# A change to a kernel

A Trainium2 kernel in raw Bass. Each change is traced through the code before it is run; then its result is given, and at the end why.

## The inputs

From the reference program:

~~~python
kernel_name = 'mk_seq_postln_d4_jaxref_r8_20bae8'
~~~

The reference program's inputs, by name, type and shape:

~~~text
L0_attn_x: float32 [4, 512, 128]
L0_attn_Wq: float32 [1024, 128]
L0_attn_Wk: float32 [1024, 128]
L0_attn_Wv: float32 [1024, 128]
L0_attn_Wa: float32 [1024, 128]
L0_attn_ba: float32 [1024]
L0_attn_Wb: float32 [16, 128]
L0_attn_bb: float32 [16]
L0_attn_Wg: float32 [1024, 128]
L0_attn_Wo: float32 [128, 1024]
L0_attn_qcw: float32 [1024, 1, 4]
L0_attn_qcb: float32 [1024]
L0_attn_kcw: float32 [1024, 1, 4]
L0_attn_kcb: float32 [1024]
L0_attn_vcw: float32 [1024, 1, 4]
L0_attn_vcb: float32 [1024]
L0_attn_ln_w: float32 [64]
L0_attn_ln_b: float32 [64]
L0_ffn_w1_w: float32 [512, 128]
L0_ffn_w1_s: float32 [512]
L0_ffn_w2_w: float32 [512, 128]
L0_ffn_w2_s: float32 [512]
L0_ffn_h1_w: float32 [512, 512]
L0_ffn_h1_s: float32 [512]
L0_ffn_h2_w: float32 [512, 512]
L0_ffn_h2_s: float32 [512]
L0_ffn_w3_w: float32 [128, 512]
L0_ffn_w3_s: float32 [128]
L1_attn_Wq: float32 [128, 128]
L1_attn_bq: float32 [128]
L1_attn_Wk: float32 [128, 128]
L1_attn_bk: float32 [128]
L1_attn_Wv: float32 [128, 128]
L1_attn_bv: float32 [128]
L1_attn_Wo: float32 [128, 128]
L1_attn_bo: float32 [128]
L1_attn_Wpk: float32 [128, 128]
L1_attn_bpk: float32 [128]
L1_attn_Wpq: float32 [128, 128]
L1_attn_bpq: float32 [128]
L1_attn_rel_emb: float32 [128, 128]
L1_ffn_t_emb: float32 [4, 128]
L1_ffn_sw1: float32 [128, 256]
L1_ffn_sb1: float32 [256]
L1_ffn_sw3: float32 [128, 256]
L1_ffn_sb3: float32 [256]
L1_ffn_sw2: float32 [256, 128]
L1_ffn_sb2: float32 [128]
L1_ffn_w1: float32 [8, 128, 128]
L1_ffn_b1: float32 [8, 128]
L1_ffn_w2: float32 [8, 128, 128]
L1_ffn_b2: float32 [8, 128]
L2_attn_time_maa_x: float32 [1, 1, 128]
L2_attn_time_maa_w: float32 [1, 1, 128]
L2_attn_time_maa_k: float32 [1, 1, 128]
L2_attn_time_maa_v: float32 [1, 1, 128]
L2_attn_time_maa_r: float32 [1, 1, 128]
L2_attn_time_maa_w1: float32 [128, 128]
L2_attn_time_maa_w2: float32 [4, 32, 128]
L2_attn_time_decay: float32 [1, 1, 128]
L2_attn_time_decay_w1: float32 [128, 64]
L2_attn_time_decay_w2: float32 [64, 128]
L2_attn_time_faaaa: float32 [8, 16]
L2_attn_W_r: float32 [128, 128]
L2_attn_W_k: float32 [128, 128]
L2_attn_W_v: float32 [128, 128]
L2_attn_W_o: float32 [128, 128]
L2_attn_ln_g: float32 [128]
L2_attn_ln_b: float32 [128]
L2_ffn_W: float32 [128, 128]
L2_ffn_b: float32 [128]
L2_ffn_V_r: float32 [128, 32]
L2_ffn_C: float32 [128, 32]
L3_attn_wq: float32 [128, 128]
L3_attn_wk: float32 [128, 128]
L3_attn_wv: float32 [128, 128]
L3_ffn_Ws1: float32 [128, 512]
L3_ffn_bs1: float32 [512]
L3_ffn_Ws2: float32 [256, 128]
L3_ffn_bs2: float32 [128]
L3_ffn_We1: float32 [12, 128, 768]
L3_ffn_be1: float32 [12, 768]
L3_ffn_We2: float32 [12, 384, 128]
L3_ffn_be2: float32 [12, 128]
L3_ffn_Wr: float32 [128, 12]
L3_ffn_br: float32 [12]
~~~

## The kernel

This version passes the check below. Parts that the changes do not touch are left out, as marked.

~~~python
import itertools
from contextlib import ExitStack
import numpy as np
import concourse.bass as bass
from concourse import mybir
F32 = mybir.dt.float32
BF16 = mybir.dt.bfloat16
ALU = mybir.AluOpType
ACT = mybir.ActivationFunctionType
AXX = mybir.AxisListType.X
P = 128
B, T = 4, 512
N = B * T
PAD = 3
TAIL = 64
EPS = 1e-5
class Chip:
    def __init__(self, nc, ctx, dram):
        self.nc, self.ctx, self.dram = nc, ctx, dram
        self.X = self.sb("X", [P, B, PAD + T + TAIL])
        self.R = self.sb("R", [P, B, T])
        self.ones_mean = self.sb("ones_mean", [P, P])
        self.ident = self.sb("ident", [P, P])
        self.eps = self.sb("eps", [P, 1])
        self.ps = ctx.enter_context(nc.psum_tensor("ps", [P, 8, 512], F32))
        self.norms = 0
        self.past = self.sem("past")
        self.pool_blanks = self.vector_blanks = None
    def sb(self, name, shape, ctx=None):
        return (ctx or self.ctx).enter_context(self.nc.sbuf_tensor(name, shape, F32))
    def sem(self, name):
        return self.ctx.enter_context(self.nc.semaphore(name))
    def block(self, ctx):
        return ctx.enter_context(self.nc.Block())
def load_start(c):
    loaded = c.sem("start_loaded")
    zeroed = c.sem("start_zeroed")
    with ExitStack() as ctx:
        block = c.block(ctx)
        @block.sync
        def _(eng):
            eng.wait_ge(zeroed, 1)
            for b in range(B):
                eng.dma_start(c.X[:, b, PAD:PAD + T], c.dram["xT"][:, b, :]).then_inc(loaded, 16)
            eng.dma_start(c.ident[:, :], c.dram["identity"]).then_inc(loaded, 16)
            eng.wait_ge(loaded, 16 * (B + 1))
        @block.vector
        def _(eng):
            eng.memset(c.X[:, :, PAD + T:], 0.0)
            eng.memset(c.X[:, :, 0:PAD], 0.0).then_inc(zeroed, 1)
            eng.memset(c.ones_mean[:, :], 1.0 / P)
            eng.memset(c.eps[:, :], EPS)
def layernorm(c, loads):
    base = B * c.norms
# ... lines 55 to 62 stand in the diff
        block = c.block(ctx)
        @block.sync
        def _(eng):
            for sem, pairs in loads:
                load_all(eng, sem, pairs)
        @block.tensor
        def _(eng):
            for b in range(B):
                eng.matmul(c.ps[:, b, :], c.ones_mean[:, :], c.R[:, b, :], start=True, stop=True).then_inc(mean, 1)
            for b in range(B):
                eng.wait_ge(squared, base + b + 1)
                eng.matmul(c.ps[:, 4 + b, :], c.ones_mean[:, :], Q[:, b, :], start=True, stop=True).then_inc(var, 1)
        @block.vector
        def _(eng):
# ... lines 77 to 100 stand in the diff
                pool_blanks(eng)
def store_end(c):
    stored = c.sem("stored")
    with ExitStack() as ctx:
        block = c.block(ctx)
        @block.sync
        def _(eng):
            for b in range(B):
                eng.dma_start(c.dram["outT"][:, b, :], c.X[:, b, PAD:PAD + T]).then_inc(stored, 16)
            eng.wait_ge(stored, 16 * B)
def load_all(eng, sem, pairs):
    for dst, src in pairs:
        eng.dma_start(dst, src).then_inc(sem, 16)
    return 16 * len(pairs)
def ternary_ffn(c):
    d = c.dram
    H = 512
    HT = H // P
    loaded, tiles = c.sem("tf_loaded"), c.sem("tf_tiles")
    act_done, dve_done = c.sem("tf_act_done"), c.sem("tf_dve_done")
    ORDER = (0, 1, 3, 2)
    tile, acts, dves = {}, {}, {}
    for b in range(B):
        for m in ORDER:
            if m == 3 and b:
                tile["out", b - 1] = len(tile) + 1
                dves["out", b - 1] = len(dves) + 1
            for side in range(2):
                tile["first", b, m, side] = len(tile) + 1
            acts["silu", b, m] = len(acts) + 1
            dves["gated", b, m] = len(dves) + 1
        for layer in range(2):
            for m in range(HT):
                tile["hidden", b, layer, m] = len(tile) + 1
                acts["gelu", b, layer, m] = len(acts) + 1
    tile["out", B - 1] = len(tile) + 1
    SPAN, ROW = 64, 256
    c.bands = [[c.nc.dram_tensor(f"da_bands{i}{j}", (UNITS * P * ROW,), F32, kind="Internal").ap() for j in range(2)] for i in range(2)]
    with ExitStack() as ctx:
        w1 = c.sb("tf_w1", [P, H], ctx)
        w2 = c.sb("tf_w2", [P, H], ctx)
        h1 = c.sb("tf_h1", [P, HT, H], ctx)
        h2 = c.sb("tf_h2", [P, HT, H], ctx)
        w3 = c.sb("tf_w3", [P, HT, P], ctx)
        s = c.sb("tf_s", [P, 4 * HT + 1], ctx)
        G = c.sb("tf_G", [P, HT, T], ctx)
        H1 = c.sb("tf_H1", [P, HT, T], ctx)
        H2 = c.sb("tf_H2", [P, HT, T], ctx)
        H3 = c.sb("tf_H3", [P, HT, T], ctx)
        pairs = [(w1[:, :], d["tf_w1"]), (w2[:, :], d["tf_w2"]), (s[:, :], d["tf_s"]), (h1[:, :, :], d["tf_h1"]),
                 (h2[:, :, :], d["tf_h2"]), (w3[:, :, :], d["tf_w3"])]
        yield [(loaded, pairs)]
        block = c.block(ctx)
        @block.sync
        def _(eng):
            eng.wait_ge(loaded, 16 * len(pairs))
            blank = c.X[:, 0, PAD + T:PAD + T + SPAN].unsqueeze(1).to_broadcast([P, UNITS, SPAN])
            for pair in c.bands:
                for side, buf in enumerate(pair):
                    dst = bass.AP(buf.tensor, buf.offset + (ROW - SPAN) * side, [[ROW, P], [P * ROW, UNITS], [1, SPAN]])
                    eng.dma_start(dst, blank).then_inc(loaded, 16)
            eng.wait_ge(loaded, 16 * (len(pairs) + 4))
        @block.tensor
        def _(eng):
            def first(b, m):
                cols = slice(m * P, (m + 1) * P)
                for side, w in enumerate((w1, w2)):
                    eng.matmul(c.ps[:, 2 * m + side, :], w[:, cols], c.X[:, b, PAD:PAD + T], start=True, stop=True).then_inc(tiles, 1)
            def hidden(b, layer, w, hid, ks):
                for i, k in enumerate(ks):
                    if layer == 0:
                        eng.wait_ge(dve_done, dves["gated", b, ks[max(i, 1)]])
                    else:
                        eng.wait_ge(act_done, acts["gelu", b, 0, k])
                    for m in range(HT):
                        mm = eng.matmul(c.ps[:, 4 * layer + m, :], w[:, k, m * P:(m + 1) * P], hid[:, k, :], start=i == 0, stop=i == HT - 1)
                        if i == HT - 1:
                            mm.then_inc(tiles, 1)
            def last(b):
                eng.wait_ge(act_done, acts["gelu", b, 1, HT - 1])
# ... lines 181 to 195 left out
        def _(eng):
            eng.wait_ge(loaded, 16 * len(pairs))
            for b in range(B):
                for m in ORDER:
                    eng.wait_ge(tiles, tile["first", b, m, 0])
                    eng.activation(G[:, m, :], c.ps[:, 2 * m, :], ACT.Silu, scale=s[:, m:m + 1]).then_inc(act_done, 1)
                for layer, out in enumerate((H2, H3)):
                    for m in range(HT):
                        eng.wait_ge(tiles, tile["hidden", b, layer, m])
                        k = (2 + layer) * HT + m
                        eng.activation(out[:, m, :], c.ps[:, 4 * layer + m, :], ACT.Gelu, scale=s[:, k:k + 1])\
# ... lines 207 to 223 left out
def hashed_ffn(c):
    d = c.dram
    E, HS = 8, 2
# ... lines 227 to 232 left out
    with ExitStack() as ctx:
# ... lines 234 to 239 left out
        bias = c.sb("hf_bias", [P, 2 * HS + 1 + 2 * E], ctx)
# ... lines 241 to 245 left out
        pairs = [(sw1[:, :], d["hf_sw1"]), (sw3[:, :], d["hf_sw3"]), (sw2[:, :, :], d["hf_sw2"]), (w1[:, :, :], d["hf_w1"]),
                 (w2[:, :, :], d["hf_w2"]), (bias[:, :], d["hf_bias"])]
# ... lines 248 to 280 left out
        def _(eng):
            eng.wait_ge(loaded, 16 * len(pairs))
            for b in range(B):
                for m in range(HS):
                    eng.wait_ge(tiles, 4 * b + 2 * m + 1)
                    eng.activation(G[:, b, m, :], c.ps[:, 4 * (b % 2) + 2 * m, :], ACT.Silu,
                                   bias=bias[:, m:m + 1]).then_inc(silus, 1)
            for r in range(E):
                for j, e in enumerate((first[r], second[r])):
                    n = 2 * r + j
                    eng.wait_ge(tiles, 4 * B + n + 1)
                    eng.activation(EH[:, r, j, :], c.ps[:, n % 8, 0:B * C], ACT.Gelu,
                                   bias=bias[:, B1 + e:B1 + e + 1]).then_inc(gelus, 1)
            eng.wait_ge(prepared, 1)
            for r in range(E):
                eng.wait_ge(outs, r + 1)
                eng.activation(O[:, r, :], c.ps[:, r, 0:B * C], ACT.Identity, scale=0.25,
                               bias=b_out[:, 2 * E + r:2 * E + r + 1]).then_inc(scaled, 1)
        @block.vector
        def _(eng):
            eng.wait_ge(loaded, 16 * len(pairs))
            for b in range(B):
                for m in range(HS):
                    eng.wait_ge(tiles, 4 * b + 2 * m + 2)
                    eng.wait_ge(silus, HS * b + m + 1)
                    eng.scalar_tensor_tensor(SH[:, m, b, :], c.ps[:, 4 * (b % 2) + 2 * m + 1, :],
                                             bias[:, HS + m:HS + m + 1], G[:, b, m, :], ALU.add, ALU.mult)\
                       .then_inc(gated, 1)
            for r in range(E):
                eng.tensor_tensor(b_out[:, r:r + 1], bias[:, B2 + first[r]:B2 + first[r] + 1],
                                  bias[:, B2 + second[r]:B2 + second[r] + 1], ALU.add).then_inc(chain, 1)
            eng.tensor_scalar(b_out[:, E:2 * E], bias[:, SB2:SB2 + 1].to_broadcast([P, E]), 0.5, None, ALU.mult).then_inc(chain, 1)
# ... lines 313 to 321 left out
def lowrank_ffn(c):
# ... lines 323 to 325 left out
    with ExitStack() as ctx:
# ... lines 327 to 329 left out
        bias = c.sb("lf_b", [P, 1], ctx)
        M = c.sb("lf_M", [P, P], ctx)
        pairs = [(W[:, :], d["lf_W"]), (V[:, :], d["lf_V"]), (C[:, :], d["lf_C"]), (bias[:, :], d["lf_b"])]
# ... lines 333 to 342 left out
        def _(eng):
# ... lines 344 to 346 left out
            for b in range(B):
                eng.wait_ge(tiles, b + 1)
                eng.scalar_tensor_tensor(c.R[:, b, :], c.ps[:, 1 + b, :], bias[:, 0:1], c.X[:, b, PAD:PAD + T],
                                         ALU.add, ALU.add)
def routed_ffn(c):
    d = c.dram
    E, HR, HS = 12, 3, 2
# ... lines 354 to 359 left out
    names = ("loaded", "experts_loaded", "logits", "chain", "gap", "sigmoids", "x_turned", "x_copied", "prefixes", "weights_turned",
             "weights_copied", "blank", "filled", "marked", "scattered", "fetched", "firsts", "seconds", "gelus", "acts", "base",
# ... lines 362 to 365 left out
    with ExitStack() as ctx:
# ... lines 367 to 373 left out
        bias = c.sb("rf_bias", [P, E * 2 * HR + 2 * HS + 1], ctx)
# ... lines 375 to 418 left out
        pairs = [(Wr[:, :], d["rf_Wr"]), (br[:, :], d["rf_br"]), (order[:, :], d["rf_order"]), (marks[:, :], d["rf_marks"]),
                 (below[:, :], d["rf_below"]), (going_on[:, :], d["rf_going_on"]), (limits[:, :], d["rf_limits"]),
                 (numbers[:, :], d["rf_numbers"]), (experts[:, :], d["rf_experts"]),
                 (be2[:, :], d["rf_be2"]), (bias[:, :], d["rf_bias"]), (Ws1[:, :, :], d["rf_Ws1"]), (Ws2[:, :, :], d["rf_Ws2"])]
# ... lines 423 to 425 left out
        ps = c.ps
# ... lines 427 to 465 left out
        def _(eng):
# ... lines 467 to 473 left out
            def shared_second(b):
                if b:
                    eng.wait_ge(s["base"], b)
# ... lines 477 to 534 left out
            eng.wait_ge(s["base"], B)
# ... lines 536 to 554 left out
        def _(eng):
            def shares(k):
                eng.activation(XT[:, k, :, P + 1], part[:, 0, :], ACT.Sigmoid, scale=(2 * k - 1) / TAU).then_inc(s["sigmoids"], 1)
# ... lines 558 to 569 left out
            for b in range(B):
                for m in range(HS):
# ... lines 572 to 574 left out
                    eng.activation(GS[:, b % 2, m, :], ps[:, 2 + m, :], ACT.Gelu, bias=bias[:, BS + HS + m:BS + HS + m + 1])\
                       .then_inc(s["gelus"], 1)
            def gelu(j):
# ... lines 578 to 580 left out
                for m in range(HR):
                    ins = eng.activation(G[:, j % 2, m, :], ps[:, 2 + j % 2, m * P:(m + 1) * P], ACT.Gelu, bias=offset[:, j, HR + m:HR + m + 1])
# ... lines 583 to 585 left out
            for j in range(SLOTS):
# ... lines 587 to 589 left out
                eng.activation(Y[:, j, :], ps[:, 6 + j % 2, 0:P], ACT.Copy, scale=XS[:, j, P + 1:ROW]).then_inc(s["kept"], 1)
        @block.vector
        def _(eng):
# ... lines 593 to 649 left out
            for b in range(B):
                for m in range(HS):
# ... lines 652 to 655 left out
                    eng.scalar_tensor_tensor(AS[:, b % 2, m, :], ps[:, 4 + m, :], bias[:, BS + m:BS + m + 1], GS[:, b % 2, m, :],
                                             ALU.add, ALU.mult).then_inc(s["acts"], 1)
                if b:
                    eng.wait_ge(s["seconds"], b)
                    eng.scalar_tensor_tensor(c.R[:, b - 1, :], ps[:, 6, :], bias[:, BS2:BS2 + 1], c.X[:, b - 1, PAD:PAD + T],
                                             ALU.add, ALU.add).then_inc(s["base"], 1)
            eng.wait_ge(s["seconds"], B)
            eng.scalar_tensor_tensor(c.R[:, B - 1, :], ps[:, 6, :], bias[:, BS2:BS2 + 1], c.X[:, B - 1, PAD:PAD + T],
                                     ALU.add, ALU.add).then_inc(s["base"], 1)
            step(eng.tensor_tensor(passed[:, :, :], owner[:, :].unsqueeze(2).to_broadcast(per_slot),
                                   experts[:, :].unsqueeze(1).to_broadcast(per_slot), ALU.is_equal))
            own_bias = bias[:, 0:E * 2 * HR].rearrange("p (m e) -> p m e", e=E)
# ... lines 668 to 698 left out
            eng.wait_ge(s["base"], B)
# ... lines 700 to 702 left out
def rwkv_attention(c):
    d = c.dram
    HS = 16
# ... lines 706 to 711 left out
    with ExitStack() as ctx:
# ... lines 713 to 735 left out
        Q = c.sb("rw_Q", [P, 2, T], ctx)
# ... lines 737 to 741 left out
        centred = rS[:, 0, :]
# ... lines 743 to 747 left out
        def _(eng):
# ... lines 749 to 780 left out
            def mean(b):
                eng.wait_ge(yo, 2 * b + 1)
                eng.matmul(TAIL, c.ones_mean[:, :], Y[:, :], start=True, stop=True).then_inc(ym, 1)
            def variance(b):
                eng.wait_ge(ys, b + 1)
                eng.matmul(TAIL, c.ones_mean[:, :], Q[:, 0, :], start=True, stop=True).then_inc(yv, 1)
# ... lines 787 to 793 left out
            for b in range(B):
                states(b)
                mean(b)
                if b + 1 < B:
                    tokens_mixed(b + 1)
                variance(b)
# ... lines 800 to 805 left out
        def _(eng):
# ... lines 807 to 809 left out
            def decays(b):
# ... lines 811 to 817 left out
                eng.activation(we[:, :], c.ps[:, 7, :], ACT.Exp, bias=maa[:, 5:6]).then_inc(act_done, 1)
                eng.wait_ge(act_done, b * ACTS + 4)
                eng.activation(wd[:, :], we[:, :], ACT.Exp, scale=-1.0).then_inc(act_done, 1)
            def square(b):
                eng.wait_ge(yc, b + 1)
                eng.activation(Q[:, 0, :], centred, ACT.Square).then_inc(ys, 1)
            def deviation(b):
                eng.wait_ge(yv, b + 1)
                eng.activation(Q[:, 1, :], TAIL, ACT.Ln, bias=c.eps[:, 0:1]).then_inc(yl, 1)
                eng.wait_ge(yl, 2 * b + 1)
                eng.activation(Q[:, 1, :], Q[:, 1, :], ACT.Exp, scale=-0.5).then_inc(yl, 1)
# ... lines 829 to 831 left out
            for b in range(B):
                square(b)
# ... lines 834 to 847 left out
        def _(eng):
# ... lines 849 to 883 left out
            def centre(b):
                eng.wait_ge(ym, b + 1)
                eng.wait_ge(yo, 2 * b + 1)
                eng.tensor_tensor(centred, Y[:, :], TAIL, ALU.subtract).then_inc(yc, 1)
            def norm(b):
                eng.wait_ge(yl, 2 * b + 2)
                eng.wait_ge(yc, b + 1)
                eng.scalar_tensor_tensor(own[:, :], centred, maa[:, 7:8], Q[:, 1, :], ALU.mult, ALU.mult).then_inc(yn, 1)
# ... lines 892 to 922 left out
DH = P // HEADS
QUAD = 4
GROUPS = HEADS // QUAD
QT = T // P
UNITS = QT * QUAD
def rotary_attention(c):
# ... lines 929 to 944 left out
    with ExitStack() as ctx:
# ... lines 946 to 961 left out
        ps = c.ps
# ... lines 963 to 1122 left out
        def _(eng):
# ... lines 1124 to 1147 left out
            def exponential(m, v):
# ... lines 1149 to 1152 left out
                eng.activation(PT[:, k % 2, h, :], ps[:, tscore_bank(UNITS * m + v), :], ACT.Exp).then_inc(s["exps"], 1)
# ... lines 1154 to 1263 left out
def relative_attention(c):
# ... lines 1265 to 1286 left out
    scale = (DH * 3) ** -0.5
# ... lines 1288 to 1298 left out
    with ExitStack() as ctx:
        W = c.sb("da_W", [P, 3, P], ctx)
        place = c.sb("da_place", [P, GROUPS, P], ctx)
        bias = c.sb("da_bias", [P, 4], ctx)
# ... lines 1303 to 1309 left out
        pairs = [(Wp, d["da_Wp"]), (rel, d["da_rel"]), (bias[:, :], d["da_bias"]), (W[:, :, :], d["da_W"]), (heads[:, :], d["da_heads"]),
                 (bv[:, :], d["da_bv"]), (bo[:, :], d["da_bo"]), (place[:, :, :], d["da_place"])]
        AT = bf16("da_AT", [P, HEADS, BAND], ctx)
        Q = bf16("da_Q", [P, 2, GROUPS, QUAD, T], ctx)
        K = bf16("da_K", [P, GROUPS, QUAD, T], ctx)
        QL, QU = Q[:, 0, :, :, :], Q[:, 1, :, :, :]
# ... lines 1316 to 1329 left out
        c.pool_blanks, c.vector_blanks = relative_pool_blanks, relative_vector_blanks
# ... lines 1331 to 1364 left out
        ps = c.ps
# ... lines 1366 to 1647 left out
        def _(eng):
# ... lines 1649 to 1653 left out
            def keep_steps(b):
# ... lines 1655 to 1658 left out
                eng.activation(step, src, ACT.Identity, bias=jump[:, 0:1])
                eng.activation(step_split[:, 0, :], src, ACT.Identity, bias=jump[:, 0:1]).then_inc(s["cast"], 1)
# ... lines 1661 to 1670 left out
            def exponential(U):
# ... lines 1672 to 1677 left out
                eng.activation(E[:, U % 2, :], ps[:, score_bank(U), :], ACT.Exp, bias=top[:, u:u + 1],
# ... lines 1679 to 1768 left out
        def _(eng):
# ... lines 1770 to 1775 left out
            def queries(b):
# ... lines 1777 to 1779 left out
                eng.tensor_scalar(F[:, QUERIES, :], ps[:, prepared_bank(b, 0), :], ends[:, 0:1], scale, ALU.add, ALU.mult).then_inc(s["sided"], 1)
            def keys(b):
                eng.wait_ge(s["projected"], projections(b, 2))
                eng.tensor_scalar(F[:, KEYS, :], ps[:, prepared_bank(b, 1), :], bias[:, Wk:Wk + 1], None, ALU.add).then_inc(s["sided"], 1)
# ... lines 1784 to 1834 left out
            table(eng.tensor_tensor(pkq[:, :, :], ps[:, 5, 0:2 * P].rearrange("p (k x) -> p k x", k=2),
                                    bias[:, PK:PQ + 1].unsqueeze(2).to_broadcast([P, 2, P]), ALU.add))
# ... lines 1837 to 1840 left out
            table(eng.tensor_tensor(ends[:, 0:1], bias[:, Wq:Wq + 1], pq_low, ALU.add))
            table(eng.tensor_scalar(chosen[:, :], heads[:, :], pq_low, -scale, ALU.mult, ALU.mult))
            table(eng.tensor_scalar(A_table[:, 0:P], pk, pk_low, None, ALU.subtract))
            table(eng.tensor_scalar(A_table[:, P:], pk_up.to_broadcast([P, BAND - P]), pk_low, None, ALU.subtract))
            table(eng.tensor_scalar(B_table[:, 0:SPAN + 1], pq_up.to_broadcast([P, SPAN + 1]), pq_low, scale, ALU.subtract, ALU.mult))
# ... lines 1846 to 1851 left out
            table(eng.tensor_scalar(B_table[:, SPAN + 1:], pq[:, 0:P - 1], pq_low, scale, ALU.subtract, ALU.mult))
# ... lines 1853 to 1889 left out
def delta_attention(c):
    d = c.dram
    M = 8
    CP = 32
# ... lines 1894 to 1896 left out
    NP = B * M
    DK = 64
# ... lines 1899 to 1905 left out
    names = ("loaded", "staged_k", "staged_q", "staged_v", "prepared", "beta_ps", "beta", "proj", "evac", "kq", "g", "gt", "kt", "ktc",
             "chain", "y", "w", "t", "wc", "upd", "decayed", "state", "o", "centred", "gate_ps",
             "gate", "var", "log", "scaled", "normed", "wo", "wo_copied", "transposed", "prefix", "prep", "whole",
             "abc", "begun", "halves", "laid")
    s = {n: c.nc.alloc_semaphore(name="dl_" + n) for n in names}
    with ExitStack() as ctx:
# ... lines 1912 to 1952 left out
        Q = c.sb("dl_Q", [P, CP * NP], ctx)
# ... lines 1954 to 1965 left out
        ps = c.ps
# ... lines 1967 to 2005 left out
        def _(eng):
# ... lines 2007 to 2104 left out
            def centre(n):
# ... lines 2106 to 2110 left out
                mm.then_inc(s["centred"], 1)
# ... lines 2112 to 2116 left out
            def variance(n):
                eng.wait_ge(s["gate"], n + 1)
                for k in range(2):
                    mm = eng.matmul(ps[:, 6 + k, :], sums[:, 0, :], Q[:, k * 512:(k + 1) * 512], start=True, stop=True)
                mm.then_inc(s["var"], 1)
# ... lines 2122 to 2128 left out
            def one_pass(n, first):
# ... lines 2130 to 2136 left out
                if not first:
                    variance(n - 1)
                project(n + 1, 2, AV, False)
                eng.wait_ge(s["evac"], (n + 1) * PROJ + AV)
                if not first:
                    eng.wait_ge(s["log"], 2 * n - 1)
# ... lines 2143 to 2177 left out
            variance(NC - 1)
            out(NC - 1)
        @block.scalar
        def _(eng):
            scale = float(DK) ** -0.5
            def evacuate(m, first, last):
                for i in range(first, last):
                    w, half = ORDER[i], i % 2
                    eng.wait_ge(s["proj"], m * PROJ + i + 1)
                    for r in range(4 * half, 4 * half + 4):
# ... lines 2188 to 2195 left out
                        ins = eng.activation(dst, src, ACT.Sigmoid if w == A else ACT.Silu, bias=vec[:, w * M + r:w * M + r + 1])
                    ins.then_inc(s["evac"], 1)
            def scaled_keys(m):
                eng.wait_ge(s["evac"], m * PROJ + 6)
                for e in range(2):
                    span = slice(e * CH, (e + 1) * CH)
                    eng.activation(kqN[:, :, span, 0], kc[:, e, :, :], ACT.Copy, scale=scale)
                    ins = eng.activation(kkN[:, :, :, span], kc[:, e, :, :].unsqueeze(2).to_broadcast([P, NP, 2, CH]), ACT.Copy, scale=scale)
                ins.then_inc(s["kq"], 1)
            def later_products(m):
                eng.wait_ge(s["g"], 2 * m + 2)
                for n in range(GR):
                    ins = eng.activation(GX[:, :, :, n, :], later_ps[:, :: -1 if n % 2 else 1, :, n, :], ACT.Copy, scale=parity[:, 2 + n:3 + n])
                ins.then_inc(s["ktc"], 1)
            def keys_across(n):
                for e in range(2):
                    eng.wait_ge(s["kt"], 2 * n + e + 1)
                    for k in range(2):
                        eng.activation(KT[:, e, k, :, :], ps[:, e, :].rearrange("p (g x) -> p g x", x=P), ACT.Copy, scale=parity[:, k:k + 1])\
                           .then_inc(s["ktc"], 1)
            def centre(n):
                eng.wait_ge(s["centred"], n + 1)
                for k in range(2):
                    eng.activation(Q[:, k * 512:(k + 1) * 512], centred_ps[:, k * 512:(k + 1) * 512], ACT.Square)
# ... lines 2220 to 2225 left out
            def deviation(n):
                eng.wait_ge(s["var"], n + 1)
                for k in range(2):
                    ins = eng.activation(Q[:, k * 512:(k + 1) * 512], ps[:, 6 + k, :], ACT.Ln, bias=c.eps[:, 0:1])
                ins.then_inc(s["log"], 1)
                eng.wait_ge(s["log"], 2 * n + 1)
                eng.activation(Q[:, :], Q[:, :], ACT.Exp, scale=-0.5).then_inc(s["log"], 1)
# ... lines 2233 to 2243 left out
            def lay_out(m, e):
# ... lines 2245 to 2248 left out
                for sign in range(2):
                    eng.activation(beta_now[:, sign, :], half_of(beta, m, e), ACT.Copy, scale=1.0 - 2.0 * sign).then_inc(s["laid"], 1)
                eng.wait_ge(s["transposed"], 3 * at - 1)
                eng.wait_ge(s["laid"], 4 * at - 9)
                for t in range(CH):
                    ins = eng.activation(bv[:, e, :, t], values[:, t, :], ACT.Copy, scale=beta_now[:, 0, t:t + 1])
                ins.then_inc(s["laid"], 1)
            def scale_decays(m, e):
                at = 2 * m + e + 1
                eng.wait_ge(s["transposed"], 3 * at)
                for t in range(CH):
                    ins = eng.activation(FB[:, e, :, t // SB, t % SB], F[:, e, :, t // SB, t % SB], ACT.Copy, scale=beta_now[:, 1, t:t + 1])
# ... lines 2261 to 2290 left out
            eng.activation(beta[:, 0:T], ps[:, 7, :], ACT.Sigmoid, bias=vec[:, BB:BB + 1]).then_inc(s["beta"], 1)
# ... lines 2292 to 2303 left out
        def _(eng):
            LINKS = 1 + 3 * SB - 1
# ... lines 2306 to 2378 left out
            def steps(n, e, u):
                base = (4 * n + 2 * e + u) * (LINKS + 1) + 1
# ... lines 2381 to 2386 left out
                def settled():
                    eng.wait_ge(s["chain"], base + count[0])
# ... lines 2389 to 2413 left out
            def end(n, e, first):
                j = 2 * n + e
                if e == 0 and not first:
                    eng.wait_ge(s["centred"], n)
# ... lines 2418 to 2425 left out
            def norm(n):
                eng.wait_ge(s["log"], 2 * n + 2)
                eng.scalar_tensor_tensor(D[:, :], centred_ps, vec[:, LW:LW + 1], Q[:, :], ALU.mult, ALU.mult).then_inc(s["scaled"], 1)
# ... lines 2429 to 2478 left out
def build(nc, dram):
    with ExitStack() as ctx:
        c = Chip(nc, ctx, dram)
        c.ln = {n: c.sem(n) for n in ("ln_mean", "ln_centred", "ln_squared", "ln_var", "ln_log", "ln_rstd")}
# ... lines 2483 to 2612 left out
~~~

## The check

Each version is built for the chip and then run in the instruction-level simulator with its race detector on. The run must end, and the outputs must be finite and agree with the reference within bounds. A version can fail by a data race, a semaphore race, a deadlock, NaN or inf, wrong values, a read of memory that it has not written, or a refusal by the build. The simulator fills memory that was never written with NaN and refuses most reads of bytes that still belong to an earlier tile.

## Change 1, to the kernel above

~~~diff
--- before.py
+++ after.py
@@ -55,8 +55,7 @@
     c.norms += 1
     pool_blanks, vector_blanks = c.pool_blanks, c.vector_blanks
     c.pool_blanks = c.vector_blanks = None
-    mean, centred, squared, var, log, rstd = (c.ln[n] for n in (
-        "ln_mean", "ln_centred", "ln_squared", "ln_var", "ln_log", "ln_rstd"))
+    mean, centred, squared, var, rstd = (c.ln[n] for n in ("ln_mean", "ln_centred", "ln_squared", "ln_var", "ln_rstd"))
     with ExitStack() as ctx:
         D = c.sb(f"ln_D{base}", [P, B, T], ctx)
         Q = c.sb(f"ln_Q{base}", [P, B, T], ctx)
@@ -77,24 +76,19 @@
             for b in range(B):
                 eng.wait_ge(mean, base + b + 1)
                 eng.tensor_tensor(D[:, b, :], c.R[:, b, :], c.ps[:, b, :], ALU.subtract).then_inc(centred, 1)
-            if vector_blanks:
-                vector_blanks(eng)
-            for b in range(B):
+            for b in range(B):
+                eng.wait_ge(var, base + b + 1)
+                eng.tensor_scalar(Q[:, b, :], c.ps[:, 4 + b, :], EPS, -0.5, ALU.add, ALU.mult).then_inc(rstd, 1)
                 eng.wait_ge(rstd, base + b + 1)
                 eng.wait_ge(centred, base + b + 1)
                 eng.tensor_tensor(c.X[:, b, PAD:PAD + T], D[:, b, :], Q[:, b, :], ALU.mult)
+            if vector_blanks:
+                vector_blanks(eng)
         @block.scalar
         def _(eng):
-            eng.preload_act_table_set("natural_log")
             for b in range(B):
                 eng.wait_ge(centred, base + b + 1)
                 eng.activation(Q[:, b, :], D[:, b, :], ACT.Square).then_inc(squared, 1)
-            for b in range(B):
-                eng.wait_ge(var, base + b + 1)
-                eng.activation(Q[:, b, :], c.ps[:, 4 + b, :], ACT.Ln, bias=c.eps[:, 0:1]).then_inc(log, 1)
-            for b in range(B):
-                eng.wait_ge(log, base + b + 1)
-                eng.activation(Q[:, b, :], Q[:, b, :], ACT.Exp, scale=-0.5).then_inc(rstd, 1)
         if pool_blanks:
             @block.gpsimd
             def _(eng):
~~~

### Trace

1. The diff, in order. Hunk 1 drops the local name `log`; `ln_log` stays allocated in `c.ln`. Hunk 2, vector: in the second loop a `wait_ge(var, ...)` and a `tensor_scalar` are added that read PSUM bank 4+b, write `Q[:, b, :]` and increment `rstd`; `vector_blanks(eng)` moves from before that loop to after it. Hunk 2, scalar: the table preload, the Ln loop (incrementing `log`) and the Exp loop (incrementing `rstd`) go. The `Square` loop stays.

2. Does any remaining line use `log`? In `layernorm` the only users were `.then_inc(log, 1)` and `wait_ge(log, base + b + 1)`, both removed. `rwkv_attention` uses its own `yl` and delta its own `s["log"]`. Closed.

3. Semaphore counts. First norm, base 0: tensor posts `mean` 1..4; vector posts `centred` 1..4; scalar waits on centred b+1 and posts `squared` 1..4; tensor waits on squared b+1 and posts `var` 1..4. Vector b=0 waits for var 1, posts rstd 1, waits for rstd 1 and centred 1. At b=2 the values are 3, at b=3 they are 4. Next norm, base 4: waits 5..8, posts 5..8. Four `rstd` increments per norm remain, from one engine, so the base formula holds.

4. Can the new vector wait form a cycle? The whole centring loop precedes it, so `centred` reaches base+4 without `var`. Squares and variance matmuls then proceed freely. No cycle in the printed chain.

5. Is `Q[:, b, :]` safe to overwrite? Its writers are Square and now the `tensor_scalar`; its reader before that overwrite is the variance matmul. Square's increment gates the matmul, and the matmul's own completion increment gates the vector write. Scalar may still write slice b+1, a disjoint slice. The same-engine read-after-write of Q needs a semaphore, since the Trainium skill's VectorE page says DRAIN does not secure it; `eng.wait_ge(rstd, base + b + 1)` supplies it. D is covered by the `centred` wait.

6. PSUM: for b=0 vector reads bank 4 after its only matmul; tensor may then be writing bank 5, 6 or 7. For b=3 it reads bank 7, the last one written. Scalar no longer touches PSUM here. No bank is shared by two engines at once.

7. Legality: the input is fp32 PSUM `[P, 512]`, the output fp32 SBUF, with two immediates and arithmetic ops on VectorE. One PSUM input is within the PSUM page's rule. The output shape equals the slice shape.

8. Removed preload: does Square still have a table? The skill says a compiler pass places a load before each activation needing one, and that cheap functions are filler in every set. The Ln and Exp activations are gone.

9. Moved `vector_blanks`: the function body is left out. The printed call is still inside the same vector block and before the context exits, and no printed line in this block waits on it. Its own memory and semaphores cannot be settled from the printed lines; nothing shown makes the move fail.

10. What value lands in Q? Formerly Ln gave ln(var + EPS), and Exp with `scale=-0.5` gave exp(-0.5·ln(var + EPS)), which is (var + EPS)^-0.5. Now the ops are `EPS, -0.5, ALU.add, ALU.mult`. With first op add and second op mult, the result is (var + EPS) · (-0.5). At var = 1 the old factor is about 1.0 and the new one about -0.5. At var = 4 they are 0.5 and -2.0. At var = 0.25 they are 2.0 and -0.125. No power is taken anywhere.

11. Does a later line undo this? `eng.tensor_tensor(c.X[:, b, PAD:PAD + T], D[:, b, :], Q[:, b, :], ALU.mult)` multiplies D directly, so X has the wrong sign and scales with the cube of the deviation. `store_end` sends X to `outT`. For any nonzero variance the factor is negative where it should be positive.

12. Could it become non-finite first? A deviation σ maps to 0.5·σ³, which shrinks below about 1.41 and grows above it. With repeated norms large inputs could overflow, or feed rwkv's Exp of Exp. The printed lines do not give the magnitudes. One norm alone yields finite wrong numbers.

13. Weighing: ordering, counts and banks close; the certain fault is `ALU.mult` with -0.5 in place of an inverse square root, wrong on every schedule. Finite mismatch is the forecast, with overflow to inf or NaN as a lesser possibility.

Verdict before the run: it gives wrong values (chance of passing: 2 in 100).

### Result

The version produced NaN or inf.

~~~text
NonfiniteError: unnamed has 70 nonfinite elements, 0.42724609375%
~~~

## Trying a fix

Step 10 found the fault, and step 12 the growth that fits the message: the 70 nonfinite elements, 0.42724609375% of 16384, in an array called only "unnamed". The second `tensor_scalar` operation must raise `var + EPS` to -0.5, where `ALU.mult` multiplies by it.

~~~diff
--- before.py
+++ after.py
@@ -79,5 +79,5 @@
             for b in range(B):
                 eng.wait_ge(var, base + b + 1)
-                eng.tensor_scalar(Q[:, b, :], c.ps[:, 4 + b, :], EPS, -0.5, ALU.add, ALU.mult).then_inc(rstd, 1)
+                eng.tensor_scalar(Q[:, b, :], c.ps[:, 4 + b, :], EPS, -0.5, ALU.add, ALU.pow).then_inc(rstd, 1)
                 eng.wait_ge(rstd, base + b + 1)
                 eng.wait_ge(centred, base + b + 1)
~~~

With `ALU.pow` the same instruction gives (var + EPS)^-0.5, the factor that Ln and Exp gave before, so X is again a normalised finite value. Waits, counts and memory are unchanged. The remaining risks are the build's acceptance of the power operation and a second fault in the moved `vector_blanks`, whose body is left out; both look small. Chance of passing: 91 in 100.

The patched version was refused by the build.

~~~text
DOES NOT COMPILE: (TensorScalarPtr: I-17025)Source Kernel "kernel:"File "kernel.py",line 81 [INTERNAL_ERROR] [NCC_IXCG864] ISA check failed
 6# 0x000055B3C538D59B in bin/walrus_driver
[cut]
~~~

### A second try, on top of the first

The first cause stands, but its patch fell short: the kernel was refused before any run, so the values remain untested. The message names "TensorScalarPtr", line 81 and NCC_IXCG864, "ISA check failed"; its end is cut. Counted from hunk 2, which opens at 76, line 81 is the `tensor_scalar` of the first try. The same instruction passed the build with `ALU.mult`, so `ALU.pow` is what the check refuses here. A repair needs an inverse root without that operation. The Trainium skill's ScalarE page gives Sqrt to ScalarE and the reciprocal to VectorE. Ln, Exp and the preload can stay out. Each hand-over needs its own count: the still allocated `ln_log` for Sqrt, and `rstd` for the reciprocal that the multiplication reads.

~~~diff
--- before.py
+++ after.py
@@ -78,6 +78,6 @@
                 eng.tensor_tensor(D[:, b, :], c.R[:, b, :], c.ps[:, b, :], ALU.subtract).then_inc(centred, 1)
             for b in range(B):
-                eng.wait_ge(var, base + b + 1)
-                eng.tensor_scalar(Q[:, b, :], c.ps[:, 4 + b, :], EPS, -0.5, ALU.add, ALU.pow).then_inc(rstd, 1)
+                eng.wait_ge(c.ln["ln_log"], base + b + 1)
+                eng.reciprocal(Q[:, b, :], Q[:, b, :]).then_inc(rstd, 1)
                 eng.wait_ge(rstd, base + b + 1)
                 eng.wait_ge(centred, base + b + 1)
@@ -90,4 +90,7 @@
                 eng.wait_ge(centred, base + b + 1)
                 eng.activation(Q[:, b, :], D[:, b, :], ACT.Square).then_inc(squared, 1)
+            for b in range(B):
+                eng.wait_ge(var, base + b + 1)
+                eng.activation(Q[:, b, :], c.ps[:, 4 + b, :], ACT.Sqrt, bias=c.eps[:, 0:1]).then_inc(c.ln["ln_log"], 1)
         if pool_blanks:
             @block.gpsimd
~~~

Sqrt gives the root of var + EPS, and its reciprocal is the old factor. `ln_log` and `rstd` each rise by four per norm, so `base` still fits, and the variance matmul has finished with `Q` before Sqrt overwrites it. No memory is added. The risks are one more activation table set under the limit of eight, the accuracy of Sqrt, and the moved `vector_blanks`, whose body is left out. Chance of passing: 82 in 100.

The patched version passed the check.

The pass confirms a correct inverse root: Sqrt on ScalarE, then the reciprocal on VectorE, each handed over by its own count; the patched version was not run on a chip. It cures the fault. Given up are the single VectorE instruction that formed the factor straight from PSUM and the retirement of `ln_log`. The moved `vector_blanks(eng)` passes here, but no run tested that move alone.

## Why change 1 failed

The rule is arithmetic: here `tensor_scalar` applies its two operations in the order written, and a -0.5 under `ALU.mult` is a factor and not an exponent. Before the change, `ACT.Ln` followed by `ACT.Exp, scale=-0.5` turned that factor into a power. A chip would execute the same formula and give wrong output; whether it reaches inf there was not tested.

The trace in hindsight. Steps 10 and 11 found the real line and its arithmetic. The miss is in the ranking of step 13. Step 12 said correctly that repeated norms could overflow and that the printed lines do not give the magnitudes, yet step 13 ranked a finite mismatch first and overflow as a lesser possibility. The verdict, wrong values, followed that ranking.

Step 12 named only rwkv's exponentials. It did not visit the products of gated activations. Together with the cubic growth from its own step, these products made nonfinite values a serious first outcome. The message does not identify the operation, so the exact route stays open. Step 9 left the moved `vector_blanks(eng)` open; the patched version keeps the move and passes.

To carry over. When a change replaces a normalising factor, such as a layer norm's inverse square root, evaluate the new formula at several inputs. If it no longer normalises, follow the growth through what comes later, such as further norms, exponentials and gated products, before forecasting finite wrong values.
